# A change to a kernel

A Trainium2 kernel in Tile. Each change is traced through the code before it is run; then its result is given, and at the end why.

## The inputs

From the reference program:

~~~python
kernel_name = 'mk_sandwich_d1_jaxref_r8_e87f48'
~~~

The reference program's inputs, by name, type and shape:

~~~text
L0_attn_hidden_states: float32 [1, 2048, 256]
L0_attn_Wqkv_w: float32 [4096, 256]
L0_attn_Wqkv_b: float32 [4096]
L0_attn_lambda_q1: float32 [128]
L0_attn_lambda_k1: float32 [128]
L0_attn_lambda_q2: float32 [128]
L0_attn_lambda_k2: float32 [128]
L0_attn_subln_w: float32 [256]
L0_attn_out_w: float32 [256, 2048]
L0_attn_out_b: float32 [256]
L0_ffn_SU_ug: float32 [256]
L0_ffn_SU_dp: float32 [1024]
L0_ffn_Wscale_ug: float32 [2048]
L0_ffn_Wscale_dp: float32 [256]
L0_ffn_W_up: float32 [1024, 256]
L0_ffn_W_gate: float32 [1024, 256]
L0_ffn_W_down: float32 [256, 1024]
~~~

## The kernel

This version passes the check below.

~~~python
import math
from contextlib import ExitStack
import concourse.bass as bass
import concourse.tile as tile
from concourse import mybir
from concourse.bass import ts
from concourse.masks import make_causal_mask, make_identity
from concourse._compat import with_exitstack
F32 = mybir.dt.float32
AF = mybir.ActivationFunctionType
ALU = mybir.AluOpType
AX = mybir.AxisListType
PSUM = bass.MemoryType.PSUM
P = 128
S = 2048
HID = 256
H = 16
KV = 8
D = 128
NPAIR = H // 2
NG = KV // 2
INTER = 1024
NT = S // P
NB = S // 512
NFC = INTER // P
NS = S // 256
EPS = 1e-5
LAMBDA_INIT = 0.8 - 0.6 * math.exp(-0.3 * 1)
SCALE = D ** (-0.5)
LAG = 3
MASKED = -1e30
LOWEST = -3e38
C_QKB = 0
C_SUBLN = 24
C_SUUG = 26
C_SUDP = 28
C_WSUG = 36
NCOL = 52
@with_exitstack
def kernel_body(
    ctx: ExitStack,
    tc: tile.TileContext,
    x: bass.AP,
    wqkvT: bass.AP,
    vbias: bass.AP,
    lams: bass.AP,
    outwT: bass.AP,
    outb: bass.AP,
    cols: bass.AP,
    wscale_dp: bass.AP,
    wupT: bass.AP,
    wgateT: bass.AP,
    wdownT: bass.AP,
    had: bass.AP,
    out: bass.AP,
):
    nc = tc.nc
    const = ctx.enter_context(tc.tile_pool(name="const", bufs=1))
    ident = const.tile([P, P], F32, name="ident")
    make_identity(nc, ident)
    mask = const.tile([P, P], F32, name="mask")
    make_causal_mask(nc, mask, MASKED)
    mhalf = const.tile([P, 4], F32, name="mhalf")
    nc.gpsimd.memset(mhalf, -0.5)
    colv = const.tile([P, NCOL], F32, name="colv")
    hadm = const.tile([P, P], F32, name="hadm")
    outb_bc = const.tile([P, HID], F32, name="outb_bc")
    nlam = const.tile([P, 1], F32, name="nlam")
    acc = const.tile([P, NT, HID], F32, name="acc")
    def rstd_of(pool, src, n, tag):
        st = pool.tile([P, 4, 6], F32, tag="st" + tag, name="st" + tag)
        mv = pool.tile([P, 4, 2], F32, tag="mv" + tag, name="mv" + tag)
        for t in range(n):
            nc.vector.bn_stats(st[:, t, :], src[:, t, :])
            nc.vector.bn_aggr(mv[:, t, :], st[:, t, :])
        ve = pool.tile([P, 4], F32, tag="ve" + tag, name="ve" + tag)
        nc.vector.tensor_scalar(ve[:, :n], mv[:, :n, 1], EPS, None, ALU.add)
        rstd = pool.tile([P, 4], F32, tag="rs" + tag, name="rs" + tag)
        nc.gpsimd.tensor_tensor(rstd[:, :n], ve[:, :n], mhalf[:, :n], ALU.pow)
        return mv, rstd
    def normalise(dst, src, mv, rstd, t):
        nc.vector.tensor_scalar(
            dst, src, mv[:, t, 0:1], rstd[:, t : t + 1], ALU.subtract, ALU.mult
        )
    x4 = x.rearrange("(b t p) d -> b p t d", p=P, t=4)
    x2 = x.rearrange("(b t p) d -> b p t d", p=P, t=2)
    outv = out.rearrange("(b t p) d -> b p t d", p=P, t=2)
    with ExitStack() as actx:
        ep = actx.enter_context(tc.tile_pool(name="ep", bufs=3))
        op = actx.enter_context(tc.tile_pool(name="op", bufs=2))
        sm = actx.enter_context(tc.tile_pool(name="sm", bufs=4))
        wop = actx.enter_context(tc.tile_pool(name="wop", bufs=1))
        qkp = actx.enter_context(tc.tile_pool(name="qkp", bufs=1))
        dram = actx.enter_context(tc.tile_pool(name="dram", bufs=4, space=bass.MemoryType.DRAM))
        ps_s = actx.enter_context(tc.tile_pool(name="ps_s", bufs=3, space=PSUM))
        ps_o = actx.enter_context(tc.tile_pool(name="ps_o", bufs=2, space=PSUM))
        actx.enter_context(tc.manual_schedule())
        heads = [qkp.tile([P, S], F32, name=f"h{j}") for j in range(6)]
        qT, kT = heads[:4], heads[4:]
        vt = qkp.tile([P, NT, HID], F32, name="v")
        xstack = ExitStack()
        xtp = xstack.enter_context(tc.tile_pool(name="xtp", bufs=1, side="right"))
        xnT = xtp.tile([P, 2, S], F32, name="xnT")
        wsrc = wqkvT.rearrange("(c p) o -> p c o", p=P)
        loaded = {}
        def load_qkv(g, engine, pieces=1):
            wq = xtp.tile([P, 2, 1024], F32, tag="wq", name=f"wq_{g}")
            vb = xtp.tile([P, 256], F32, tag="vb", name=f"vb_{g}")
            step = 512 // pieces
            for lo in range(0, 512, step):
                engine.dma_start(
                    wq[:, :, lo : lo + step], wsrc[:, :, g * 512 + lo : g * 512 + lo + step]
                )
            for lo, at in ((512, 2048 + g * 256), (768, 3072 + g * 256)):
                engine.dma_start(wq[:, :, lo : lo + 256], wsrc[:, :, at : at + 256])
            nc.gpsimd.dma_start(vb, vbias[:, ts(g, 256)].to_broadcast([P, 256]))
            loaded[g] = wq, vb
        wos = {}
        def load_wo(g):
            wo = wop.tile([P, 2, 2, HID], F32, tag="wo", name=f"wo_{g}")
            nc.gpsimd.dma_start(
                wo.rearrange("p h c o -> p (h c) o"),
                outwT[ts(g, 512), :].rearrange("(k p) o -> p k o", p=P),
            )
            wos[g] = wo
        def scale_wo(g):
            for c in range(2):
                nc.vector.tensor_scalar(
                    wos[g][:, :, c, :],
                    wos[g][:, :, c, :],
                    colv[:, C_SUBLN + c : C_SUBLN + c + 1],
                    1.0 - LAMBDA_INIT,
                    ALU.mult,
                    ALU.mult,
                )
        def project_heads(g, nb, j2, both=True):
            wq, _ = loaded[g]
            cols4 = ts(nb, 512)
            pp = ps_s.tile([P, 1024], F32, tag="sc", name=f"pp_{g}_{nb}_{j2}")
            for h in range(2):
                j = 2 * j2 + h
                for c in range(2):
                    nc.tensor.matmul(
                        pp[:, ts(h, 512)],
                        lhsT=wq[:, c, ts(j, P)],
                        rhs=xnT[:, c, cols4],
                        start=(c == 0),
                        stop=(c == 1),
                    )
            for h in range(2):
                j = 2 * j2 + h
                col = g * 4 + j if j < 4 else H + g * 2 + j - 4
                bias = colv[:, C_QKB + col : C_QKB + col + 1]
                dst = heads[j][:, cols4]
                if h == 0 or not both:
                    nc.scalar.activation(dst, pp[:, ts(h, 512)], AF.Identity, bias=bias)
                else:
                    nc.vector.tensor_scalar(dst, pp[:, ts(h, 512)], bias, None, ALU.add)
        def project_values(g, nb):
            wq, vb = loaded[g]
            pp = ps_s.tile([P, 1024], F32, tag="sc", name=f"pv_{g}_{nb}")
            for t in range(4):
                for c in range(2):
                    nc.tensor.matmul(
                        pp[:, ts(t, 256)],
                        lhsT=xnT[:, c, ts(nb * 4 + t, P)],
                        rhs=wq[:, c, 768:1024],
                        start=(c == 0),
                        stop=(c == 1),
                    )
            nc.vector.tensor_tensor(
                vt[:, ts(nb, 4), :],
                pp.rearrange("p (t e) -> p t e", e=256),
                vb.unsqueeze(1).to_broadcast([P, 4, 256]),
                ALU.add,
            )
        class Unit:
            def __init__(self, g, i, ps):
                self.g, self.i, self.ps = g, i, ps
                self.np = len(ps)
                self.nk = i + 1
                self.L = self.nk * P
                self.ng = self.nk if self.np == 2 else (self.nk + 1) // 2
                self.n = f"{g}_{i}_{ps[0]}"
            def half(self, h):
                return [(h, 0), (h, 1)] if self.np == 2 else [(0, h)]
        def begin(u):
            u.es = [ep.tile([P, S], F32, tag=f"e{m}", name=f"e{m}_{u.n}", bufs=2 + m) for m in range(2)]
            u.mx = sm.tile([P, 4, 2], F32, tag="mx", name=f"mx_{u.n}")
            u.last = sm.tile([P, 4], F32, tag="last", name=f"last_{u.n}")
            u.nb = sm.tile([P, 4], F32, tag="nb", name=f"nb_{u.n}")
            u.d = sm.tile([P, 2, 2], F32, tag="d", name=f"d_{u.n}")
        def scores(u, half):
            for a, m in u.half(half):
                k0 = 2 * a + m
                p = u.ps[a]
                e = u.es[m][:, a * u.L : (a + 1) * u.L]
                nch = (u.L + 1023) // 1024
                best = LOWEST
                for c in range(nch):
                    w = min(1024, u.L - c * 1024)
                    sc = ps_s.tile([P, 1024], F32, tag="sc", name=f"sc_{u.n}_{k0}_{c}")
                    for lo in range(0, w, 512):
                        ww = min(512, w - lo)
                        nc.tensor.matmul(
                            sc[:, lo : lo + ww],
                            lhsT=qT[2 * p + m][:, ts(u.i, P)],
                            rhs=kT[m][:, c * 1024 + lo : c * 1024 + lo + ww],
                            start=True,
                            stop=True,
                        )
                    full = w if c < nch - 1 else w - P
                    if full:
                        nc.vector.tensor_scalar(
                            e[:, c * 1024 : c * 1024 + full],
                            sc[:, :full],
                            1.0,
                            best,
                            ALU.mult,
                            ALU.max,
                            accum_out=u.mx[:, k0, c : c + 1],
                        )
                        best = u.mx[:, k0, c : c + 1]
                    if c == nch - 1:
                        nc.vector.tensor_tensor_reduce(
                            e[:, u.L - P : u.L],
                            sc[:, full : full + P],
                            mask,
                            1.0,
                            best,
                            ALU.add,
                            ALU.max,
                            accum_out=u.last[:, k0 : k0 + 1],
                        )
            lo, hi = (2 * half, 2 * half + 2) if u.np == 2 else (half, half + 1)
            nc.vector.tensor_scalar(u.nb[:, lo:hi], u.last[:, lo:hi], -SCALE, None, ALU.mult)
        def exponentials(u, half):
            for a, m in u.half(half):
                e = u.es[m][:, a * u.L : (a + 1) * u.L]
                nc.scalar.activation(
                    e,
                    e,
                    AF.Exp,
                    bias=u.nb[:, 2 * a + m : 2 * a + m + 1],
                    scale=SCALE,
                    accum_out=u.d[:, a, m : m + 1],
                )
        def pad(u):
            if u.np == 1 and u.nk % 2:
                nc.gpsimd.memset(u.es[0][:, u.L : u.L + P], 0.0)
        def combine(u):
            d1, d2 = u.d[:, : u.np, 0], u.d[:, : u.np, 1]
            r2 = sm.tile([P, 2], F32, tag="r2", name=f"r2_{u.n}")
            nc.vector.reciprocal(r2[:, : u.np], d2)
            cf = sm.tile([P, 2], F32, tag="cf", name=f"cf_{u.n}")
            nc.vector.scalar_tensor_tensor(
                cf[:, : u.np], d1, nlam, r2[:, : u.np], ALU.mult, ALU.mult
            )
            u.ed = sm.tile([P, 2], F32, tag="ed", name=f"ed_{u.n}", bufs=8)
            for a in range(u.np):
                e0, e1 = (u.es[m][:, a * u.L : (a + 1) * u.L] for m in range(2))
                nc.vector.scalar_tensor_tensor(
                    e0, e1, cf[:, a : a + 1], e0, ALU.mult, ALU.add
                )
            turn(u)
            nc.vector.scalar_tensor_tensor(
                u.ed[:, : u.np], d1, EPS, d1, ALU.mult, ALU.mult
            )
        def turn(u):
            e, x = u.es
            ng = u.ng
            xv = x[:, : 256 * ng].rearrange("p (g a c r) -> p r g a c", a=4, g=ng, r=2)
            order = "p (r g a c) -> p r g a c" if u.np == 2 else "p (g r a c) -> p r g a c"
            ev = e[:, : 256 * ng].rearrange(order, g=ng, r=2, a=4)
            for r in range(2):
                nc.vector.transpose(xv[:, r], ev[:, r])
            dr = dram.tile([NT // 2, 4, 32, 4, 64], F32, tag="dr", name=f"dr_{u.n}")
            nc.sync.dma_start(
                dr[:ng].rearrange("g b q a w -> (b q) g (a w)"),
                x[:, : 256 * ng].rearrange("p (g w) -> p g w", g=ng),
            )
            u.pt = ep.tile([P, S], F32, tag="pt", name=f"pt_{u.n}")
            for a in range(4):
                nc.sync.dma_start(
                    u.pt[ts(a, 32), : 256 * ng].rearrange("p (k w) -> p k w", w=64),
                    dr[:ng, :, :, a, :].rearrange("g b q w -> q (g b) w"),
                )
        def values(u):
            po = ps_o.tile([P, 512], F32, tag="o", name=f"po_{u.n}")
            ptv = u.pt[:, : 256 * u.ng].rearrange("p (g q r) -> p g r q", q=P, r=2)
            for a in range(u.np):
                for kc in range(u.nk):
                    g, r = (kc, a) if u.np == 2 else (kc // 2, kc % 2)
                    nc.tensor.matmul(
                        po[:, ts(a, HID)],
                        lhsT=ptv[:, g, r, :],
                        rhs=vt[:, kc, :],
                        start=(kc == 0),
                        stop=(kc == u.i),
                    )
            u.osb = op.tile([P, 512], F32, tag="osb", name=f"osb_{u.n}")
            nc.scalar.copy(u.osb[:, : u.np * HID], po[:, : u.np * HID])
            junk = op.tile([P, HID], F32, tag="junk", name=f"junk_{u.n}", bufs=1)
            u.ss = sm.tile([P, 2], F32, tag="ss", name=f"ss_{u.n}")
            for a in range(u.np):
                nc.scalar.activation(
                    junk, u.osb[:, ts(a, HID)], AF.Square, accum_out=u.ss[:, a : a + 1]
                )
        def inverse(u):
            w = sm.tile([P, 2], F32, tag="u", name=f"u_{u.n}")
            nc.vector.scalar_tensor_tensor(
                w[:, : u.np], u.ss[:, : u.np], 1.0 / 256.0, u.ed[:, : u.np], ALU.mult, ALU.add
            )
            u.f = sm.tile([P, 2], F32, tag="f", name=f"f_{u.n}")
            nc.gpsimd.tensor_tensor(u.f[:, : u.np], w[:, : u.np], mhalf[:, : u.np], ALU.pow)
        def turn_out(u):
            pt = ps_o.tile([P, 512], F32, tag="o", name=f"pot_{u.n}")
            for c in range(2 * u.np):
                nc.tensor.transpose(pt[:, ts(c, P)], u.osb[:, ts(c, P)], ident)
            u.oT = op.tile([P, 512], F32, tag="oT", name=f"oT_{u.n}")
            nc.scalar.copy(u.oT[:, : u.np * HID], pt[:, : u.np * HID])
        def project_out(u):
            u.po = ps_o.tile([P, 512], F32, tag="o", name=f"pout_{u.n}")
            for a in range(u.np):
                for c in range(2):
                    nc.tensor.matmul(
                        u.po[:, ts(a, HID)],
                        lhsT=u.oT[:, ts(2 * a + c, P)],
                        rhs=wos[u.g][:, u.ps[a], c, :],
                        start=(c == 0),
                        stop=(c == 1),
                    )
        def accumulate(u):
            for a in range(u.np):
                before = outb_bc if u.g == 0 and u.ps[a] == 0 else acc[:, u.i, :]
                nc.vector.scalar_tensor_tensor(
                    acc[:, u.i, :], u.po[:, ts(a, HID)], u.f[:, a : a + 1], before, ALU.mult, ALU.add
                )
        pstack = ExitStack()
        xin = pstack.enter_context(tc.tile_pool(name="xin", bufs=3, side="right"))
        xsm = pstack.enter_context(tc.tile_pool(name="xsm", bufs=2, side="right"))
        xts = []
        for b in range(NB):
            xt = xin.tile([P, 4, HID], F32, tag="xt", name=f"xt_{b}")
            nc.sync.dma_start(xt, x4[b])
            xts.append(xt)
        nc.gpsimd.dma_start(colv, cols)
        load_qkv(0, nc.scalar, pieces=2)
        def norm_in(b):
            xt = xts[b]
            mv, rstd = rstd_of(xsm, xt, 4, "x")
            for t in range(4):
                normalise(xt[:, t, :], xt[:, t, :], mv, rstd, t)
        def turn_in(b):
            xt = xts[b]
            pst = ps_s.tile([P, 1024], F32, tag="sc", name=f"pst_{b}").rearrange(
                "p (c q) -> p c q", c=2
            )
            for t in range(4):
                for c in range(2):
                    nc.tensor.transpose(pst[:, c, ts(t, P)], xt[:, t, ts(c, P)], ident)
            nc.scalar.copy(xnT[:, 0, ts(b, 512)], pst[:, 0])
            nc.vector.tensor_copy(xnT[:, 1, ts(b, 512)], pst[:, 1])
        lt = xsm.tile([P, 4, D], F32, tag="lt", name="lt", bufs=1)
        def load_lambdas():
            nc.gpsimd.dma_start(
                lt.rearrange("p k d -> p (k d)"), lams.to_broadcast([P, 4 * D])
            )
            load_wo(0)
            nc.gpsimd.dma_start(outb_bc, outb.to_broadcast([P, HID]))
            nc.gpsimd.dma_start(hadm, had)
        def lambdas():
            ls = xsm.tile([P, 2], F32, tag="ls", name="ls", bufs=1)
            for k in range(2):
                nc.vector.tensor_mul(lt[:, 2 * k, :], lt[:, 2 * k, :], lt[:, 2 * k + 1, :])
            nc.vector.tensor_reduce(
                ls, lt.rearrange("p (k two) d -> p k two d", two=2)[:, :, 0, :], AX.X, ALU.add
            )
            le = xsm.tile([P, 2], F32, tag="le", name="le", bufs=1)
            nc.scalar.activation(le, ls, AF.Exp)
            nc.vector.scalar_tensor_tensor(
                nlam, le[:, 1:2], LAMBDA_INIT, le[:, 0:1], ALU.subtract, ALU.subtract
            )
            scale_wo(0)
        ffn = {}
        def load_ffn():
            xstack.close()
            ffw = actx.enter_context(tc.tile_pool(name="ffw", bufs=1, side="right"))
            ffn["up"] = ffw.tile([P, 2, INTER], F32, name="wup")
            ffn["gate"] = ffw.tile([P, 2, INTER], F32, name="wgate")
            ffn["down"] = ffw.tile([P, NFC, HID], F32, name="wdown")
            nc.gpsimd.dma_start(ffn["up"], wupT.rearrange("(c p) f -> p c f", p=P))
            nc.gpsimd.dma_start(ffn["gate"], wgateT.rearrange("(c p) f -> p c f", p=P))
            nc.gpsimd.dma_start(ffn["down"], wdownT.rearrange("(c p) o -> p c o", p=P))
            ffn["tmp_stack"] = ExitStack()
            ffn["tmp"] = ffn["tmp_stack"].enter_context(
                tc.tile_pool(name="fold", bufs=1, side="right")
            )
            ffn["wsd"] = ffn["tmp"].tile([P, HID], F32, name="wsd")
            nc.gpsimd.dma_start(ffn["wsd"], wscale_dp.to_broadcast([P, HID]))
        def mix_in(which):
            w = ffn[which]
            sd = ffn["tmp"].tile([P, 2, INTER], F32, tag="t0", name=f"sd_{which}")
            nc.vector.tensor_add(sd[:, 0, :], w[:, 0, :], w[:, 1, :])
            nc.vector.tensor_sub(sd[:, 1, :], w[:, 0, :], w[:, 1, :])
            ffn["mixed"] = sd
        def fold_in(which):
            w, sd = ffn[which], ffn["mixed"]
            for c in range(2):
                pf = ps_s.tile([P, 1024], F32, tag="sc", name=f"pf_{which}_{c}")
                for k in range(2):
                    nc.tensor.matmul(
                        pf[:, ts(k, 512)],
                        lhsT=hadm,
                        rhs=sd[:, c, ts(k, 512)],
                        start=True,
                        stop=True,
                    )
                nc.vector.tensor_scalar(
                    w[:, c, :],
                    pf,
                    colv[:, C_SUUG + c : C_SUUG + c + 1],
                    1.0 / 16.0,
                    ALU.mult,
                    ALU.mult,
                )
        def mix_down(n):
            h = 1 << n
            src = ffn["mixed"] if n else ffn["down"]
            bt = ffn["tmp"].tile([P, NFC, HID], F32, tag=f"t{n % 2}", name=f"bt{n}")
            sv = src.rearrange("p (g two h) o -> p g two (h o)", two=2, h=h)
            dv = bt.rearrange("p (g two h) o -> p g two (h o)", two=2, h=h)
            nc.vector.tensor_add(dv[:, :, 0, :], sv[:, :, 0, :], sv[:, :, 1, :])
            nc.vector.tensor_sub(dv[:, :, 1, :], sv[:, :, 0, :], sv[:, :, 1, :])
            ffn["mixed"] = bt
            if n == 2:
                nc.vector.tensor_scalar(ffn["wsd"], ffn["wsd"], 1.0 / 32.0, None, ALU.mult)
        def fold_down(q):
            src = ffn["mixed"]
            pf = ps_s.tile([P, 1024], F32, tag="sc", name=f"pfd_{q}")
            for k in range(2):
                nc.tensor.matmul(
                    pf[:, ts(k, 512)],
                    lhsT=hadm,
                    rhs=src[:, 4 * q + 2 * k : 4 * q + 2 * k + 2, :],
                    start=True,
                    stop=True,
                )
            for k in range(4):
                j = 4 * q + k
                nc.vector.scalar_tensor_tensor(
                    ffn["down"][:, j, :],
                    pf[:, ts(k, HID)],
                    colv[:, C_SUDP + j : C_SUDP + j + 1],
                    ffn["wsd"],
                    ALU.mult,
                    ALU.mult,
                )
        def open_ffn():
            ffn["tmp_stack"].close()
            ffn["p"] = actx.enter_context(tc.tile_pool(name="fp", bufs=3, side="right"))
        def load_x(b):
            ffn["xr", b] = ffn["p"].tile([P, 2, HID], F32, tag="xr", name=f"xr_{b}", bufs=2)
            nc.gpsimd.dma_start(ffn["xr", b], x2[b])
        def front1(b):
            ffn["ln", b] = rstd_of(ffn["p"], acc[:, ts(b, 2), :], 2, "a")
        def front2(b):
            y = acc[:, ts(b, 2), :]
            for t in range(2):
                normalise(y[:, t, :], y[:, t, :], *ffn["ln", b], t)
            nc.vector.tensor_add(y, ffn["xr", b], y)
            ffn["ln", b] = rstd_of(ffn["p"], y, 2, "b")
        def front3(b):
            for t in range(2):
                normalise(ffn["xr", b][:, t, :], acc[:, 2 * b + t, :], *ffn["ln", b], t)
        def turn_ffn(b):
            xr = ffn["xr", b]
            tx = ps_o.tile([P, 512], F32, tag="o", name=f"tx_{b}")
            for c in range(2):
                for t in range(2):
                    nc.tensor.transpose(tx[:, ts(2 * c + t, P)], xr[:, t, ts(c, P)], ident)
            xnT = ffn["p"].tile([P, 2, 256], F32, tag="fxnT", name=f"fxnT_{b}", bufs=2)
            nc.scalar.copy(xnT.rearrange("p c q -> p (c q)"), tx)
            ffn["xnT", b] = xnT
        def hidden(b, k):
            ps = ps_s.tile([P, 1024], F32, tag="sc", name=f"gu_{b}_{k}")
            xnT = ffn["xnT", b]
            for j in range(2):
                fc = 2 * k + j
                for n, which in enumerate(("gate", "up")):
                    for c in range(2):
                        nc.tensor.matmul(
                            ps[:, ts(2 * j + n, 256)],
                            lhsT=ffn[which][:, c, ts(fc, P)],
                            rhs=xnT[:, c, :],
                            start=(c == 0),
                            stop=(c == 1),
                        )
            for j in range(2):
                fc = 2 * k + j
                pg, pu = ps[:, ts(2 * j, 256)], ps[:, ts(2 * j + 1, 256)]
                wsu = colv[:, C_WSUG + fc : C_WSUG + fc + 1]
                wsg = colv[:, C_WSUG + NFC + fc : C_WSUG + NFC + fc + 1]
                hT = ffn["p"].tile([P, 256], F32, tag="hT", name=f"hT_{b}_{fc}", bufs=11)
                nc.scalar.activation(hT, pg, AF.Sigmoid, scale=wsg)
                nc.vector.scalar_tensor_tensor(hT, pg, wsg, hT, ALU.mult, ALU.mult)
                nc.vector.scalar_tensor_tensor(hT, pu, wsu, hT, ALU.mult, ALU.mult)
                ffn["hT", b, fc] = hT
        def back(b):
            pd = ps_o.tile([P, 2, HID], F32, tag="o", name=f"pd_{b}")
            for t in range(2):
                for fc in range(NFC):
                    nc.tensor.matmul(
                        pd[:, t, :],
                        lhsT=ffn["hT", b, fc][:, ts(t, P)],
                        rhs=ffn["down"][:, fc, :],
                        start=(fc == 0),
                        stop=(fc == NFC - 1),
                    )
            ffn["pd", b] = pd
        def finish1(b, lo=0, n=2):
            ffn["ln", b, lo] = rstd_of(ffn["p"], ffn["pd", b][:, lo : lo + n, :], n, "c")
        def finish2(b, lo=0, n=2):
            tag, bufs = ("xr", 2) if lo else ("y", 1)
            z = ffn["p"].tile([P, 2, HID], F32, tag=tag, name=f"y_{b}_{lo}", bufs=bufs)[:, :n, :]
            for t in range(n):
                normalise(z[:, t, :], ffn["pd", b][:, lo + t, :], *ffn["ln", b, lo], t)
            nc.vector.tensor_add(z, z, acc[:, 2 * b + lo : 2 * b + lo + n, :])
            nc.sync.dma_start(outv[b][:, lo : lo + n, :], z)
        def ffn_pieces():
            for b in range(NS - 1, -1, -1):
                prev, nxt = b + 1 < NS, b > 0
                if nxt:
                    load_x(b - 1)
                yield hidden(b, 0)
                if nxt:
                    front2(b - 1)
                if prev:
                    yield back(b + 1)
                    finish1(b + 1)
                yield hidden(b, 1)
                if nxt:
                    front3(b - 1)
                if prev:
                    finish2(b + 1)
                yield hidden(b, 2)
                if nxt:
                    turn_ffn(b - 1)
                    if b > 1:
                        front1(b - 2)
                yield hidden(b, 3)
            back(0)
            for lo in range(2):
                finish1(0, lo, 1)
                finish2(0, lo, 1)
        pieces = ffn_pieces()
        def ffn_piece():
            next(pieces, None)
        units = []
        for g in range(NG):
            short = [Unit(g, i, (0, 1)) for i in range(NT // 2)]
            long = [Unit(g, i, (p,)) for i in range(NT // 2, NT) for p in range(2)]
            if g == 0:
                units += short + long
            else:
                units += [
                    Unit(g, i, (p,)) for i in range(NT - 1, NT // 2 - 1, -1) for p in range(2)
                ] + short[::-1]
        place = {(u.g, u.i, u.ps[0]): k for k, u in enumerate(units)}
        before, mid, between, after = {}, {}, {}, {}
        def put(where, step, f, *args, **kw):
            where.setdefault(step, []).append(lambda: f(*args, **kw))
        def put_block(where, steps, g, nb, parts, both=True):
            for step, part in zip(steps, parts):
                if part == 3:
                    put(where, step, project_values, g, nb)
                else:
                    put(where, step, project_heads, g, nb, part, both=both)
        put(before, 0, norm_in, 0)
        put(before, 0, load_lambdas)
        put(before, 0, turn_in, 0)
        put_block(before, [0] * 2, 0, 0, [2, 0], both=False)
        put(before, 0, norm_in, 1)
        put(before, 0, turn_in, 1)
        put_block(before, [0] * 2, 0, 0, [1, 3], both=False)
        put(before, 0, norm_in, 2)
        put_block(mid, [0] * 2, 0, 1, [0, 1], both=False)
        put(between, 0, turn_in, 2)
        put_block(between, [0] * 2, 0, 1, [2, 3], both=False)
        put(between, 0, lambdas)
        put(mid, 1, norm_in, 3)
        put_block(mid, [1] * 2, 0, 2, [0, 1], both=False)
        put_block(between, [1, 1], 0, 2, [2, 3], both=False)
        put(mid, 2, turn_in, 3)
        put_block(between, [2, 3, 3, 4], 0, 3, range(4), both=False)
        put(after, 4, pstack.close)
        for g in range(1, NG):
            end = place[g, NT - 1, 0]
            put(after, end - 12, load_qkv, g, nc.sync)
            put(after, end + LAG, load_wo, g)
            put(mid, end + LAG + 1, scale_wo, g)
            if g == 1:
                for nb in range(3):
                    put_block(between, [end + 5 - 2 * nb, end + 6 - 2 * nb], g, nb, [0, 1])
                put_block(before, [end] * 2, g, 3, [0, 1])
                for nb in range(4):
                    put_block(before, [end], g, nb, [2])
                    put_block(after, [end + 2], g, nb, [3])
            else:
                put_block(between, [end - 5, end - 4, end - 4, end - 3], g, 3, range(4))
                put_block(between, [end - 3, end - 3, end - 2, end - 2], g, 2, range(4))
                put_block(between, [end - 2, end - 1, end - 1], g, 1, range(3))
                put_block(after, [end - 1, end], g, 1, [3])
                put_block(before, [end], g, 0, [2])
                put_block(between, [end, end + 1], g, 0, [0, 1])
                put_block(after, [end + 2], g, 0, [3])
        last = len(units)
        first = place[NG - 1, NT - 1, 0]
        put(after, first + 3, load_ffn)
        put(after, first + 5, mix_in, "up")
        put(after, first + 6, fold_in, "up")
        put(after, first + 6, mix_in, "gate")
        put(after, first + 7, fold_in, "gate")
        for n in range(3):
            put(after, first + 8 + n, mix_down, n)
        put(after, first + 11, fold_down, 0)
        put(after, first + 12, fold_down, 1)
        put(after, first + 12, open_ffn)
        put(after, first + 12, load_x, NS - 1)
        for j, part in enumerate((front1, front2, front3)):
            put(after, first + 14 + j, part, NS - 1)
        put(after, first + 16, front1, NS - 2)
        put(before, last - 5, turn_ffn, NS - 1)
        for where, step, count in (
            *((w, last - 4 + j, 1) for j in range(4) for w in (between, after)),
            *((w, last + j, 1) for j in range(LAG + 1) for w in (before, between)),
            (after, last + LAG + 1, 6 * NS),
        ):
            for _ in range(count):
                put(where, step, ffn_piece)
        at = lambda k: units[k] if 0 <= k < len(units) else None
        for step in range(len(units) + LAG + 2):
            for f in before.get(step, ()):
                f()
            new, mixed = at(step), at(step - 1)
            ripe, out1, out2 = at(step - LAG), at(step - LAG - 1), at(step - LAG - 2)
            if new:
                begin(new)
                scores(new, 0)
                exponentials(new, 0)
            if out1:
                inverse(out1)
            if out2:
                accumulate(out2)
            if mixed:
                combine(mixed)
            for f in mid.get(step, ()):
                f()
            if new:
                pad(new)
                scores(new, 1)
            if out1:
                turn_out(out1)
            for f in between.get(step, ()):
                f()
            if ripe:
                values(ripe)
            if new:
                exponentials(new, 1)
            if out1:
                project_out(out1)
            for f in after.get(step, ()):
                f()
def _hadamard(n):
    import numpy as np
    h = np.ones((1, 1), np.float32)
    while len(h) < n:
        h = np.block([[h, h], [h, -h]])
    return np.ascontiguousarray(h, dtype=np.float32)
def kernel(**inputs):
    import numpy as np
    import concourse.bacc as bacc
    from concourse.bass_utils import run_bass_kernel_spmd
    a = {k: np.asarray(v) for k, v in inputs.items()}
    at, ff = "L0_attn_", "L0_ffn_"
    def columns(v):
        return v.reshape(-1, P).T
    def row(*vs):
        return np.ascontiguousarray(np.concatenate([v.reshape(1, -1) for v in vs], axis=1))
    xin = a[at + "hidden_states"]
    qkvb = a[at + "Wqkv_b"]
    nqk = (H + KV) * D
    arrays = {
        "x": xin.reshape(S, HID),
        "wqkvT": a[at + "Wqkv_w"].T,
        "vbias": row(qkvb[nqk:]),
        "lams": row(*(a[at + "lambda_" + n] for n in ("q1", "k1", "q2", "k2"))),
        "outwT": a[at + "out_w"].T,
        "outb": row(a[at + "out_b"]),
        "cols": np.concatenate(
            [
                columns(v)
                for v in (
                    qkvb[:nqk],
                    a[at + "subln_w"],
                    a[ff + "SU_ug"],
                    a[ff + "SU_dp"],
                    a[ff + "Wscale_ug"],
                )
            ],
            axis=1,
        ),
        "wscale_dp": row(a[ff + "Wscale_dp"]),
        "wupT": a[ff + "W_up"].T,
        "wgateT": a[ff + "W_gate"].T,
        "wdownT": a[ff + "W_down"].T,
        "had": _hadamard(P),
    }
    nc = bacc.Bacc("TRN2", target_bir_lowering=False, num_devices=1)
    feeds, args = {}, []
    for name, v in arrays.items():
        v = np.ascontiguousarray(v)
        feeds[f"in_{name}"] = v
        args.append(
            nc.dram_tensor(f"in_{name}", v.shape, mybir.dt.from_np(v.dtype), kind="ExternalInput").ap()
        )
    args.append(nc.dram_tensor("out_0", (S, HID), F32, kind="ExternalOutput").ap())
    with tile.TileContext(nc) as tc:
        kernel_body(tc, *args)
    r = run_bass_kernel_spmd(nc, [feeds], core_ids=[0])
    return r.results[0]["out_0"].reshape(xin.shape)
~~~

## The check

Each version is built for the chip and then run in the instruction-level simulator with its race detector on. The run must end, and the outputs must be finite and agree with the reference within bounds. A version can fail by a data race, a semaphore race, a deadlock, NaN or inf, wrong values, a read of memory that it has not written, or a refusal by the build. The simulator fills memory that was never written with NaN and refuses most reads of bytes that still belong to an earlier tile. Tile gives a tile its slot at its first write; tiles of one tag take their slots in the order in which the code first writes them, while other ready work may be reordered; a deadlock over slots is found when the kernel is built. The race detector takes semaphore waits and drains, with what follows from them, as order. Queue order serves between TensorE's matmuls and transposes, except in the row-tile case below; on another engine it does not order a compute instruction's write after an earlier compute instruction's read, whatever the distance. It also counts as data races, when nothing orders them, two engines on one PSUM bank and 32-partition quadrant, reads included; two matmuls from different row tiles of one tiling mode into one bank and quadrant; and two Pool instructions in which different Q7 cores both read or both write the same 16 partitions, the cores being counted from each operand's start partition. A wait on an engine's compute instruction covers its earlier compute instructions. Most reads of SBUF or PSUM bytes last written under another tensor's name are refused, padding included.

## Change 1, to the kernel above

~~~diff
--- before.py
+++ after.py
@@ -58,12 +58,14 @@
     const = ctx.enter_context(tc.tile_pool(name="const", bufs=1))
     ident = const.tile([P, P], F32, name="ident")
     make_identity(nc, ident)
-    mask = const.tile([P, P], F32, name="mask")
-    make_causal_mask(nc, mask, MASKED)
+    hadm = const.tile([P, P], F32, name="hadm")
+    make_causal_mask(nc, hadm, MASKED)
+    mask = const.tile([P, 64], F32, name="mask")
+    for p in range(2):
+        nc.gpsimd.tensor_copy(mask[ts(p, 64), :], hadm[ts(p, 64), ts(p, 64)])
     mhalf = const.tile([P, 4], F32, name="mhalf")
     nc.gpsimd.memset(mhalf, -0.5)
     colv = const.tile([P, NCOL], F32, name="colv")
-    hadm = const.tile([P, P], F32, name="hadm")
     outb_bc = const.tile([P, HID], F32, name="outb_bc")
     nlam = const.tile([P, 1], F32, name="nlam")
     acc = const.tile([P, NT, HID], F32, name="acc")
@@ -95,8 +97,8 @@
         ps_s = actx.enter_context(tc.tile_pool(name="ps_s", bufs=3, space=PSUM))
         ps_o = actx.enter_context(tc.tile_pool(name="ps_o", bufs=2, space=PSUM))
         actx.enter_context(tc.manual_schedule())
-        heads = [qkp.tile([P, S], F32, name=f"h{j}") for j in range(6)]
-        qT, kT = heads[:4], heads[4:]
+        qT = [qkp.tile([P, NT, 2, 2, 64], F32, name=f"q{m}") for m in range(2)]
+        kT = [qkp.tile([P, S], F32, name=f"k{m}") for m in range(2)]
         vt = qkp.tile([P, NT, HID], F32, name="v")
         xstack = ExitStack()
         xtp = xstack.enter_context(tc.tile_pool(name="xtp", bufs=1, side="right"))
@@ -151,11 +153,16 @@
                 j = 2 * j2 + h
                 col = g * 4 + j if j < 4 else H + g * 2 + j - 4
                 bias = colv[:, C_QKB + col : C_QKB + col + 1]
-                dst = heads[j][:, cols4]
+                src = pp[:, ts(h, 512)]
+                if j < 4:
+                    dst = qT[h][:, ts(nb, 4), :, j2, :].rearrange("d t s q -> d (t s) q")
+                    src = src.rearrange("d (t q) -> d t q", q=64)
+                else:
+                    dst = kT[h][:, cols4]
                 if h == 0 or not both:
-                    nc.scalar.activation(dst, pp[:, ts(h, 512)], AF.Identity, bias=bias)
+                    nc.scalar.activation(dst, src, AF.Identity, bias=bias)
                 else:
-                    nc.vector.tensor_scalar(dst, pp[:, ts(h, 512)], bias, None, ALU.add)
+                    nc.vector.tensor_scalar(dst, src, bias, None, ALU.add)
         def project_values(g, nb):
             wq, vb = loaded[g]
             pp = ps_s.tile([P, 1024], F32, tag="sc", name=f"pv_{g}_{nb}")
@@ -175,15 +182,23 @@
                 ALU.add,
             )
         class Unit:
-            def __init__(self, g, i, ps):
-                self.g, self.i, self.ps = g, i, ps
-                self.np = len(ps)
+            def __init__(self, g, i, subs):
+                self.g, self.i, self.subs = g, i, subs
+                self.ns = len(subs)
                 self.nk = i + 1
-                self.L = self.nk * P
-                self.ng = self.nk if self.np == 2 else (self.nk + 1) // 2
-                self.n = f"{g}_{i}_{ps[0]}"
+                self.L = [i * P + 64 * (s + 1) for s in subs]
+                self.at = [a * self.nk * P for a in range(self.ns)]
+                self.ng = self.nk if self.ns == 2 else (self.nk + 1) // 2
+                self.n = f"{g}_{i}_{subs[0]}"
             def half(self, h):
-                return [(h, 0), (h, 1)] if self.np == 2 else [(0, h)]
+                return [(h, 0), (h, 1)] if self.ns == 2 else [(0, h)]
+            def part(self, m, a):
+                return self.es[m][:, self.at[a] : self.at[a] + self.L[a]]
+        def cuts(L):
+            if L % 512 == 64 and L > 64:
+                first = 320 if L == 576 else 704
+                return [first, L - first]
+            return [min(1024, L - c) for c in range(0, L, 1024)]
         def begin(u):
             u.es = [ep.tile([P, S], F32, tag=f"e{m}", name=f"e{m}_{u.n}", bufs=2 + m) for m in range(2)]
             u.mx = sm.tile([P, 4, 2], F32, tag="mx", name=f"mx_{u.n}")
@@ -193,26 +208,26 @@
         def scores(u, half):
             for a, m in u.half(half):
                 k0 = 2 * a + m
-                p = u.ps[a]
-                e = u.es[m][:, a * u.L : (a + 1) * u.L]
-                nch = (u.L + 1023) // 1024
+                L = u.L[a]
+                e = u.part(m, a)
                 best = LOWEST
-                for c in range(nch):
-                    w = min(1024, u.L - c * 1024)
+                at = 0
+                for c, w in enumerate(cuts(L)):
                     sc = ps_s.tile([P, 1024], F32, tag="sc", name=f"sc_{u.n}_{k0}_{c}")
                     for lo in range(0, w, 512):
                         ww = min(512, w - lo)
                         nc.tensor.matmul(
                             sc[:, lo : lo + ww],
-                            lhsT=qT[2 * p + m][:, ts(u.i, P)],
-                            rhs=kT[m][:, c * 1024 + lo : c * 1024 + lo + ww],
+                            lhsT=qT[m][:, u.i, u.subs[a]].rearrange("d p q -> d (p q)"),
+                            rhs=kT[m][:, at + lo : at + lo + ww],
                             start=True,
                             stop=True,
                         )
-                    full = w if c < nch - 1 else w - P
+                    ends = at + w == L
+                    full = w - 64 if ends else w
                     if full:
                         nc.vector.tensor_scalar(
-                            e[:, c * 1024 : c * 1024 + full],
+                            e[:, at : at + full],
                             sc[:, :full],
                             1.0,
                             best,
@@ -221,10 +236,10 @@
                             accum_out=u.mx[:, k0, c : c + 1],
                         )
                         best = u.mx[:, k0, c : c + 1]
-                    if c == nch - 1:
+                    if ends:
                         nc.vector.tensor_tensor_reduce(
-                            e[:, u.L - P : u.L],
-                            sc[:, full : full + P],
+                            e[:, L - 64 : L],
+                            sc[:, full : full + 64],
                             mask,
                             1.0,
                             best,
@@ -232,11 +247,12 @@
                             ALU.max,
                             accum_out=u.last[:, k0 : k0 + 1],
                         )
-            lo, hi = (2 * half, 2 * half + 2) if u.np == 2 else (half, half + 1)
+                    at += w
+            lo, hi = (2 * half, 2 * half + 2) if u.ns == 2 else (half, half + 1)
             nc.vector.tensor_scalar(u.nb[:, lo:hi], u.last[:, lo:hi], -SCALE, None, ALU.mult)
         def exponentials(u, half):
             for a, m in u.half(half):
-                e = u.es[m][:, a * u.L : (a + 1) * u.L]
+                e = u.part(m, a)
                 nc.scalar.activation(
                     e,
                     e,
@@ -246,31 +262,32 @@
                     accum_out=u.d[:, a, m : m + 1],
                 )
         def pad(u):
-            if u.np == 1 and u.nk % 2:
-                nc.gpsimd.memset(u.es[0][:, u.L : u.L + P], 0.0)
+            lo, hi = u.L[0], (u.at[1] if u.ns == 2 else 256 * u.ng)
+            if hi > lo:
+                nc.gpsimd.memset(u.es[0][:, lo:hi], 0.0)
         def combine(u):
-            d1, d2 = u.d[:, : u.np, 0], u.d[:, : u.np, 1]
+            d1, d2 = u.d[:, : u.ns, 0], u.d[:, : u.ns, 1]
             r2 = sm.tile([P, 2], F32, tag="r2", name=f"r2_{u.n}")
-            nc.vector.reciprocal(r2[:, : u.np], d2)
+            nc.vector.reciprocal(r2[:, : u.ns], d2)
             cf = sm.tile([P, 2], F32, tag="cf", name=f"cf_{u.n}")
             nc.vector.scalar_tensor_tensor(
-                cf[:, : u.np], d1, nlam, r2[:, : u.np], ALU.mult, ALU.mult
+                cf[:, : u.ns], d1, nlam, r2[:, : u.ns], ALU.mult, ALU.mult
             )
             u.ed = sm.tile([P, 2], F32, tag="ed", name=f"ed_{u.n}", bufs=8)
-            for a in range(u.np):
-                e0, e1 = (u.es[m][:, a * u.L : (a + 1) * u.L] for m in range(2))
+            for a in range(u.ns):
+                e0, e1 = u.part(0, a), u.part(1, a)
                 nc.vector.scalar_tensor_tensor(
                     e0, e1, cf[:, a : a + 1], e0, ALU.mult, ALU.add
                 )
             turn(u)
             nc.vector.scalar_tensor_tensor(
-                u.ed[:, : u.np], d1, EPS, d1, ALU.mult, ALU.mult
+                u.ed[:, : u.ns], d1, EPS, d1, ALU.mult, ALU.mult
             )
         def turn(u):
             e, x = u.es
             ng = u.ng
             xv = x[:, : 256 * ng].rearrange("p (g a c r) -> p r g a c", a=4, g=ng, r=2)
-            order = "p (r g a c) -> p r g a c" if u.np == 2 else "p (g r a c) -> p r g a c"
+            order = "p (r g a c) -> p r g a c" if u.ns == 2 else "p (g r a c) -> p r g a c"
             ev = e[:, : 256 * ng].rearrange(order, g=ng, r=2, a=4)
             for r in range(2):
                 nc.vector.transpose(xv[:, r], ev[:, r])
@@ -286,56 +303,73 @@
                     dr[:ng, :, :, a, :].rearrange("g b q w -> q (g b) w"),
                 )
         def values(u):
-            po = ps_o.tile([P, 512], F32, tag="o", name=f"po_{u.n}")
+            u.po = ps_o.tile([P, 512], F32, tag="o", name=f"po_{u.n}")
             ptv = u.pt[:, : 256 * u.ng].rearrange("p (g q r) -> p g r q", q=P, r=2)
-            for a in range(u.np):
+            for a in range(u.ns):
                 for kc in range(u.nk):
-                    g, r = (kc, a) if u.np == 2 else (kc // 2, kc % 2)
+                    g, r = (kc, a) if u.ns == 2 else (kc // 2, kc % 2)
                     nc.tensor.matmul(
-                        po[:, ts(a, HID)],
+                        u.po[:, ts(a, HID)],
                         lhsT=ptv[:, g, r, :],
                         rhs=vt[:, kc, :],
                         start=(kc == 0),
                         stop=(kc == u.i),
                     )
-            u.osb = op.tile([P, 512], F32, tag="osb", name=f"osb_{u.n}")
-            nc.scalar.copy(u.osb[:, : u.np * HID], po[:, : u.np * HID])
             junk = op.tile([P, HID], F32, tag="junk", name=f"junk_{u.n}", bufs=1)
             u.ss = sm.tile([P, 2], F32, tag="ss", name=f"ss_{u.n}")
-            for a in range(u.np):
+            for a in range(u.ns):
                 nc.scalar.activation(
-                    junk, u.osb[:, ts(a, HID)], AF.Square, accum_out=u.ss[:, a : a + 1]
+                    junk, u.po[:, ts(a, HID)], AF.Square, accum_out=u.ss[:, a : a + 1]
                 )
         def inverse(u):
             w = sm.tile([P, 2], F32, tag="u", name=f"u_{u.n}")
             nc.vector.scalar_tensor_tensor(
-                w[:, : u.np], u.ss[:, : u.np], 1.0 / 256.0, u.ed[:, : u.np], ALU.mult, ALU.add
+                w[:, : u.ns], u.ss[:, : u.ns], 1.0 / 256.0, u.ed[:, : u.ns], ALU.mult, ALU.add
             )
             u.f = sm.tile([P, 2], F32, tag="f", name=f"f_{u.n}")
-            nc.gpsimd.tensor_tensor(u.f[:, : u.np], w[:, : u.np], mhalf[:, : u.np], ALU.pow)
+            nc.gpsimd.tensor_tensor(u.f[:, : u.ns], w[:, : u.ns], mhalf[:, : u.ns], ALU.pow)
+        def scale_out(u):
+            u.osb = op.tile([P, 512], F32, tag="osb", name=f"osb_{u.n}")
+            for a in range(u.ns):
+                nc.scalar.activation(
+                    u.osb[:, ts(a, HID)], u.po[:, ts(a, HID)], AF.Copy, scale=u.f[:, a : a + 1]
+                )
+        turned = {}
         def turn_out(u):
-            pt = ps_o.tile([P, 512], F32, tag="o", name=f"pot_{u.n}")
-            for c in range(2 * u.np):
-                nc.tensor.transpose(pt[:, ts(c, P)], u.osb[:, ts(c, P)], ident)
-            u.oT = op.tile([P, 512], F32, tag="oT", name=f"oT_{u.n}")
-            nc.scalar.copy(u.oT[:, : u.np * HID], pt[:, : u.np * HID])
+            if (u.g, u.i) not in turned:
+                turned[u.g, u.i] = op.tile([P, 2, 2, P], F32, tag="oT", name=f"oT_{u.g}_{u.i}"), []
+            oT, have = turned[u.g, u.i]
+            pt = ps_o.tile([P, 512], F32, tag="o", name=f"pot_{u.n}")[:, : u.ns * HID].rearrange(
+                "d (c p s q) -> d c p s q", c=2, p=2, q=64
+            )
+            for a in range(u.ns):
+                for c in range(2):
+                    nc.tensor.transpose(
+                        pt[:, c, :, a, :], u.osb[:, a * HID + c * P : a * HID + (c + 1) * P], ident
+                    )
+            lo = 64 * u.subs[0]
+            nc.scalar.copy(
+                oT[:, :, :, lo : lo + 64 * u.ns].rearrange("d c p q -> d (c p) q"),
+                pt.rearrange("d c p s q -> d (c p) (s q)"),
+            )
+            have += u.subs
+        def complete(u):
+            return u and (u.g, u.i) in turned and len(turned[u.g, u.i][1]) == 2
         def project_out(u):
-            u.po = ps_o.tile([P, 512], F32, tag="o", name=f"pout_{u.n}")
-            for a in range(u.np):
+            oT, _ = turned[u.g, u.i]
+            u.pout = ps_o.tile([P, 512], F32, tag="o", name=f"pout_{u.n}")
+            for p in range(2):
                 for c in range(2):
                     nc.tensor.matmul(
-                        u.po[:, ts(a, HID)],
-                        lhsT=u.oT[:, ts(2 * a + c, P)],
-                        rhs=wos[u.g][:, u.ps[a], c, :],
-                        start=(c == 0),
-                        stop=(c == 1),
+                        u.pout[:, :HID],
+                        lhsT=oT[:, c, p, :],
+                        rhs=wos[u.g][:, p, c, :],
+                        start=(p == 0 and c == 0),
+                        stop=(p == 1 and c == 1),
                     )
         def accumulate(u):
-            for a in range(u.np):
-                before = outb_bc if u.g == 0 and u.ps[a] == 0 else acc[:, u.i, :]
-                nc.vector.scalar_tensor_tensor(
-                    acc[:, u.i, :], u.po[:, ts(a, HID)], u.f[:, a : a + 1], before, ALU.mult, ALU.add
-                )
+            before = acc[:, u.i, :] if u.g else outb_bc
+            nc.vector.tensor_add(acc[:, u.i, :], u.pout[:, :HID], before)
         pstack = ExitStack()
         xin = pstack.enter_context(tc.tile_pool(name="xin", bufs=3, side="right"))
         xsm = pstack.enter_context(tc.tile_pool(name="xsm", bufs=2, side="right"))
@@ -559,14 +593,10 @@
         units = []
         for g in range(NG):
             short = [Unit(g, i, (0, 1)) for i in range(NT // 2)]
-            long = [Unit(g, i, (p,)) for i in range(NT // 2, NT) for p in range(2)]
-            if g == 0:
-                units += short + long
-            else:
-                units += [
-                    Unit(g, i, (p,)) for i in range(NT - 1, NT // 2 - 1, -1) for p in range(2)
-                ] + short[::-1]
-        place = {(u.g, u.i, u.ps[0]): k for k, u in enumerate(units)}
+            rows = range(NT // 2, NT) if g == 0 else range(NT - 1, NT // 2 - 1, -1)
+            long = [Unit(g, i, (h,)) for i in rows for h in range(2)]
+            units += short + long if g == 0 else long + short[::-1]
+        place = {(u.g, u.i, u.subs[0]): k for k, u in enumerate(units)}
         before, mid, between, after = {}, {}, {}, {}
         def put(where, step, f, *args, **kw):
             where.setdefault(step, []).append(lambda: f(*args, **kw))
@@ -650,7 +680,8 @@
                 exponentials(new, 0)
             if out1:
                 inverse(out1)
-            if out2:
+                scale_out(out1)
+            if out2 and hasattr(out2, "pout"):
                 accumulate(out2)
             if mixed:
                 combine(mixed)
@@ -667,7 +698,7 @@
                 values(ripe)
             if new:
                 exponentials(new, 1)
-            if out1:
+            if complete(out1):
                 project_out(out1)
             for f in after.get(step, ()):
                 f()
~~~

### Trace

1. The hunks.
- const: `hadm` first holds the causal mask; `mask` becomes [128,64], filled by two Pool copies.
- `qT` becomes two tiles [128,16,2,2,64] laid out (tile, sub-block s, pair, q); `kT` two tiles [128,2048].
- `project_heads` writes q through a strided view.
- `Unit` covers 64-query sub-blocks of both pairs; `L` becomes a list; `at`, `part`, `cuts` are new.
- `scores` uses `cuts` and a 64-wide masked tail; `exponentials`, `combine`, `turn` use `part`/`ns`; `pad` gets a new range.
- `values` keeps `u.po` (tag "o", pool `ps_o`, bufs=2) and drops the copy to `osb`; `scale_out` is new.
- `turn_out` transposes into a strided PSUM view and shares `oT` per (g,i); `project_out` sums four matmuls; `accumulate` is one add.
- Unit list and step loop: `scale_out`, `hasattr(out2,"pout")`, `complete`.

2. Mask. Copy p reads `hadm[ts(p,64), ts(p,64)]` and writes `mask[ts(p,64), :]`. Source and destination start at the same partition, 0 then 64. The diagonal block gives rows p*64+q' the pattern key' ≤ q', right for both pairs. Counted from each start partition, p=0 covers partitions 0-63 and p=1 covers 64-127, disjoint. The body of `make_causal_mask` is not printed. If it writes 128 partitions on Pool, core 4 writes 64-79, which copy p=1 reads as core 0: a write-then-read on one tile, which Tile tracks. The later `nc.gpsimd.dma_start(hadm, had)` writes after those reads on the same tile and is tracked too. `fold_in` reads `hadm` only afterwards.

3. q layout. For j<4, j=2*j2+h, so pair=j2 and m=h, matching the old `qT[2*p+m]`. In `qT[h][:, ts(nb,4), :, j2, :]` the strides are t 256, s 128, q 1; 256=2×128, so `(t s)` merges into 8 runs of 64, equal to src `d t q` with 8×64. `qT[m][:, u.i, sub]` is 128 contiguous columns (p q): output row p*64+q'. SBUF is unchanged at 2×16 KiB + 2×8 KiB = 48 KiB.

4. Can group g's q projection overwrite a block group g-1 still needs? Part j2=0 and j2=1 are now both read by every unit. For g=1, `end`=24; nb=2 parts land at steps 25 and 26 (`between`), and group 1's unit for i=11 is at 24+8=32. nb=1 lands at 27, 28 and nb=0 at 29, 30, before the short units from 40. nb=3 is in `before` 24. Group 0 has finished scoring at 23. For g=2 (descending order), nb=3 lands at end-5.., long after i≥12; nb=2 at end-3; nb=1 parts 0,1 at end-2 and end-1, after i=4 at step end-5; k of nb=1 at end-1, while i=0 reads only keys 0..127. nb=0 q lands at end, end+1. For group 0, step 0 has parts 2,0,1 of block 0 in `before`. All reads follow their writes.

5. `cuts`. L=64: [64], full=0, tail only. L=576: [320,256]. L=1088: [704,384]. L=1600: 1600%512=64, [704,896]. L=2048: [1024,1024]. L=1984: [1024,960]. At most two chunks, so `mx[:,k0,c]` with c≤1 fits; each matmul starts at lo=0 or 512 and stays in one bank.

6. Does `turn` read unwritten bytes of `es[0]`? Short i=2: at=[0,384], L=[320,384]; parts cover 0..320 and 384..768, pad 320..384, 256*ng=768. Long i=8 sub 0: L=1088, ng=5, pad 1088..1280; sub 1: L=1152, pad to 1280. Long i=15 sub 1: L=2048=hi, no pad. Zero probabilities multiply the masked half of the last `vt` block. Covered in every case.

7. Numbers. `f` is per (pair, query) row, and `scale_out` applies it as a per-partition scale before the transpose. `oT[:, c, p, :]` then holds 128 queries per pair, and the four matmuls sum both pairs. `before` is `outb_bc` once for g=0. Correct.

8. Slots of tag "o" (bufs=2), with the longer life of `po`. Order in a step: `scale_out(out1)` releases po; `accumulate(out2)` releases pout; `turn_out` takes pot, freed by its own copy; `values(ripe)` takes po; `project_out` takes pout. After `accumulate` both slots are free; pot comes and goes; po and pout then fill both. The attention steps fit exactly.

9. FFN tiles share tag "o". `last`=96; units 88..95 are short, so each has a pout. `turn_ffn(7)` in `before` step 91 needs tx. Live then: po of unit 87 (values, step 90) and pout of unit 86? Units 86, 87 are i=8 sub 0 and sub 1 (72+14, 72+15). At step 90 out1=86 is incomplete, so no pout. One slot is free and tx fits.

10. Pieces. Step 92 `between`: hidden(7,0). `after` 92: front2(6), prev false, hidden(7,1). Step 93 `between`: front3(6), hidden(7,2). Step 93 `after`: `turn_ffn(6)` takes tx. At that point `values(ripe)` of step 93 holds po of unit 90, and `project_out(out1)` holds pout of unit 89 (short, complete). Both slots are live.

11. Can either slot be released without tx? pout_89 is released by `accumulate` on VectorE in step 94. po_90 is released by `scale_out` on ScalarE in step 94, after `inverse`. In the passing code po was freed by `nc.scalar.copy(u.osb...)` inside `values`, so tx had a slot. `turn_ffn` issues `nc.scalar.copy(xnT..., tx)` on ScalarE at step 93, ahead of `scale_out(90)` in code order. After it come front1(5) and hidden(7,3) with TensorE matmuls, Sigmoid on ScalarE and `scalar_tensor_tensor` on VectorE. Step 94 then runs `scores(94,0)`, whose VectorE ops need TensorE matmuls, before `accumulate(89)`.

12. Following the cycle under `tc.manual_schedule()`. The Trainium skill, page "PSUM — Partial Sum Buffer", states that ScalarE and VectorE queues are strict FIFO and matmuls run in program order. If the queues keep code order, the tx transposes wait for a slot; hidden(7,3) matmuls wait behind them; its VectorE ops wait on those; `accumulate(89)` waits behind those; `scale_out(90)` waits behind the tx copy. No slot frees. If ready work is reordered, `accumulate(89)` depends only on pout_89 and `acc`, and could move ahead and free a slot. The body of `manual_schedule` is not printed; the hand-placed step tables and the name point to code order.

13. Later pieces deepen the pressure. `back(7)` in `after` 94 takes pd, again with po_91 and pout_90 live, and pd lives until finish2(7), which adds a third long-lived tile over two slots.

14. Remaining places. The transpose output `pt[:, c, :, a, :]` is two runs of 64 fp32 inside one bank, aligned; for ns=1 it is contiguous. `oT` with bufs=2: a long pair keeps one tile across two steps, released by `project_out`. `po` is now read by ScalarE only. The copy view `(c p)` of `oT` merges, 256=2×128.

15. Weighing. Layout, padding and arithmetic close. The fault is a third live tile of tag "o" at `turn_ffn(6)` in step 93, while both releases are issued later in queues blocked behind it. The expected result is a deadlock over PSUM slots found at build. A refusal of the strided transpose output ranks below it; a pass would need the scheduler to lift `accumulate` ahead.

Verdict before the run: it deadlocks (chance of passing: 17 in 100).

### Result

The version deadlocked.

~~~text
DeadlockException: Deadlock detected!
Tile tx_6_8038 (needed by I-8039, InstMatmult from kernel.py::515) is waiting for a slot of tag 'o' of pool 'ps_o' (bufs=2); all of that tag's slots are held by po_3_5_0_8014, pout_3_6_0_8033.
If the tiles on a line above must be live at the same time, raise bufs= for their tag or give some of them another tag.
  line 759, in kernel: with tile.TileContext(nc) as tc:
~~~

## Trying a fix

Steps 10 to 12 found this: po_3_5_0_8014 and pout_3_6_0_8033 fill `bufs=2` when tx_6_8038 asks. The trace did not compare Pool copy p=1, which writes partitions 64-79 as core 0, with the `memset` of `mhalf`, which writes them as core 4.

~~~diff
--- before.py
+++ after.py
@@ -63,5 +63,5 @@
     mask = const.tile([P, 64], F32, name="mask")
     for p in range(2):
-        nc.gpsimd.tensor_copy(mask[ts(p, 64), :], hadm[ts(p, 64), ts(p, 64)])
+        nc.vector.tensor_copy(mask[ts(p, 64), :], hadm[ts(p, 64), ts(p, 64)])
     mhalf = const.tile([P, 4], F32, name="mhalf")
     nc.gpsimd.memset(mhalf, -0.5)
@@ -316,9 +316,11 @@
                         stop=(kc == u.i),
                     )
+            u.osb = op.tile([P, 512], F32, tag="osb", name=f"osb_{u.n}")
+            nc.scalar.copy(u.osb[:, : u.ns * HID], u.po[:, : u.ns * HID])
             junk = op.tile([P, HID], F32, tag="junk", name=f"junk_{u.n}", bufs=1)
             u.ss = sm.tile([P, 2], F32, tag="ss", name=f"ss_{u.n}")
             for a in range(u.ns):
                 nc.scalar.activation(
-                    junk, u.po[:, ts(a, HID)], AF.Square, accum_out=u.ss[:, a : a + 1]
+                    junk, u.osb[:, ts(a, HID)], AF.Square, accum_out=u.ss[:, a : a + 1]
                 )
         def inverse(u):
@@ -330,8 +332,7 @@
             nc.gpsimd.tensor_tensor(u.f[:, : u.ns], w[:, : u.ns], mhalf[:, : u.ns], ALU.pow)
         def scale_out(u):
-            u.osb = op.tile([P, 512], F32, tag="osb", name=f"osb_{u.n}")
             for a in range(u.ns):
                 nc.scalar.activation(
-                    u.osb[:, ts(a, HID)], u.po[:, ts(a, HID)], AF.Copy, scale=u.f[:, a : a + 1]
+                    u.osb[:, ts(a, HID)], u.osb[:, ts(a, HID)], AF.Copy, scale=u.f[:, a : a + 1]
                 )
         turned = {}
~~~

The copy in `values` frees po before project_out and tx, restoring the passing kernel's slot order; PSUM is already full at 3×2+2 banks, so raising `bufs` is no way out. `osb` lives from `values` to `turn_out` one step later, within its two slots, and is scaled in place. Mask copies on VectorE have tracked waits. The strided transpose output and the numbers remain unproven, a modest risk. Chance of passing: 84 in 100.

The patched version passed the check.

The run confirms that copying po out in `values` closes the deadlock. The patch cures it, at the price of the direct PSUM read and one more ScalarE copy; it was not run on a chip. No message speaks of this Pool pair, and the build stopped before the race detector could run. The check's rule goes by cores and partitions, so that `mask` and `mhalf` are separate tiles does not take the pair out of it; it counts only when nothing orders the two. The move to VectorE was not tested alone.

## Why change 1 failed

The deciding rule is that a slot goes back at its tile's last use, and that use must not queue behind the instruction waiting for the slot. Before the change, `nc.scalar.copy(u.osb..., po...)` in `values` gave po back before `turn_ffn` asked. The message names the two holders and the waiting tile, but not the instructions that would release them. In code order both releases, `accumulate(89)` and `scale_out(90)`, come after the work that waits for tx, and `tc.manual_schedule()`, which keeps each engine in code order, then leaves no way out.

On a chip. The build stops while the instructions are being ordered, so no program exists and nothing reaches a chip.

The trace in hindsight. Steps 10 and 11 decided it. Step 13 holds for the failing version: counting pieces, `back(7)` is the sixth, in `after` 94, with po_91 and pout_90 live. The build stopped before it, so that second shortage is read from the code; freeing po inside `values` eases it too. Step 12 rested on the unprinted `manual_schedule`, step 2 on the unprinted `make_causal_mask`. Step 2 also compared the two Pool copies only with each other and with `hadm`, and so did not see copy p=1 against the `memset` of `mhalf`. The result settles that `accumulate` is not lifted ahead. The patched version keeps the strided transpose output, so the build accepts it.

To carry over. When a change moves the last use of a tile later in the code, count the live tiles of that tag at each first write, including those of interleaved stages that share the tag. Where they exceed `bufs`, check whether the releasing instruction depends on the waiting one or is queued behind it.
